# A change to a kernel

A Trainium2 kernel in Tile. Each change is traced through the code before it is run; then its result is given, and at the end why.

## The inputs

From the reference program:

~~~python
kernel_name = 'mk_gnn_ffn_d4_gnn_r16_d9afd5'
~~~

The reference program's inputs, by name, type and shape:

~~~text
x: float32 [625, 512]
src: int32 [20000]
dst: int32 [20000]
edge_type_32: int32 [20000]
edge_weight: float32 [20000]
edge_weight1: float32 [20000, 1]
L0_gnn_weight: float32 [8, 512, 512]
L0_gnn_bias: float32 [512]
L0_ffn_Wg: float32 [512, 16]
L0_ffn_bg: float32 [16]
L0_ffn_We: float32 [16, 512, 512]
L0_ffn_be: float32 [16, 512]
L1_gnn_W_conv: float32 [512, 128]
L1_gnn_b_conv: float32 [128]
L1_gnn_W_lin: float32 [128, 512]
L1_gnn_b_lin: float32 [512]
L1_ffn_gate_weight: float32 [1, 512, 8]
L1_ffn_experts: float32 [8, 512, 512]
L2_gnn_bases: float32 [8, 512, 512]
L2_gnn_w_comp: float32 [32, 8]
L2_gnn_h_bias: float32 [512]
L2_ffn_W_ih: float32 [4, 2048, 512]
L2_ffn_W_hh: float32 [4, 2048, 512]
L2_ffn_b_ih: float32 [4, 2048]
L2_ffn_b_hh: float32 [4, 2048]
L2_ffn_W_sel: float32 [4, 1536]
L2_ffn_b_sel: float32 [4]
L3_gnn_W1: float32 [512, 1024]
L3_gnn_att_src1: float32 [4, 256]
L3_gnn_att_dst1: float32 [4, 256]
L3_gnn_b1: float32 [1024]
L3_gnn_W2: float32 [1024, 1024]
L3_gnn_att_src2: float32 [4, 256]
L3_gnn_att_dst2: float32 [4, 256]
L3_gnn_b2: float32 [1024]
L3_gnn_fcW: float32 [1024, 512]
L3_gnn_fcb: float32 [512]
L3_ffn_r_w1: float32 [512, 128]
L3_ffn_r_b1: float32 [128]
L3_ffn_r_w2: float32 [128, 3]
L3_ffn_r_b2: float32 [3]
L3_ffn_wq0: float32 [512, 512]
L3_ffn_wk0: float32 [512, 512]
L3_ffn_wv0: float32 [512, 512]
L3_ffn_wo0: float32 [512, 512]
L3_ffn_wq1: float32 [512, 512]
L3_ffn_wk1: float32 [512, 256]
L3_ffn_wv1: float32 [512, 256]
L3_ffn_wo1: float32 [512, 512]
L3_ffn_wq2: float32 [512, 512]
L3_ffn_wk2: float32 [512, 64]
L3_ffn_wv2: float32 [512, 64]
L3_ffn_wo2: float32 [512, 512]
~~~

## The kernel

This version passes the check below. Parts that the changes do not touch are left out, as marked.

~~~python
from contextlib import ExitStack
import concourse.bass as bass
import concourse.tile as tile
from concourse import mybir
from concourse._compat import with_exitstack
from concourse.masks import make_identity
F32 = mybir.dt.float32
F16 = mybir.dt.float16
BF16 = mybir.dt.bfloat16
I32 = mybir.dt.int32
U32 = mybir.dt.uint32
AF = mybir.ActivationFunctionType
ALU = mybir.AluOpType
AX = mybir.AxisListType
PSUM = bass.MemoryType.PSUM
DRAM = bass.MemoryType.DRAM
N = 625
D = 512
E = 20000
P = 125
NT = N // P
DC = D // 128
EC = E // P
SPLIT = ((0, 512), (512, N))
class _Kernel:
    def __init__(self, tc, a, out):
        self.tc, self.nc, self.a, self.out = tc, tc.nc, a, out
    def row_bcast(self, ap, n, parts=P):
        return bass.AP(tensor=ap.tensor, offset=ap.offset, ap=[[0, parts], [1, n]])
    def layer_norm(self, pool):
        nc, x = self.nc, self.x
        st = pool.tile([P, NT, 6], F32, name="ln_st")
        mv = pool.tile([P, NT, 2], F32, name="ln_mv")
        rs = pool.tile([P, NT], F32, name="ln_rs")
        xn = pool.tile([P, NT, D], F32, name="ln_x")
# ... lines 36 to 46 left out
    def transpose_nodes(self, src, dst, psum):
        nc = self.nc
        for t in range(NT):
            ps = psum.tile([128, DC, P], F32, name="tr_ps")
            for c in range(DC):
                nc.tensor.transpose(ps[:, c, :], src[:, t, c * 128 : (c + 1) * 128], self.ident[:P, :P])
            nc.vector.tensor_copy(dst[:, :, t * P : (t + 1) * P], ps)
    def setup(self, ctx):
        tc, nc, a = self.tc, self.nc, self.a
        const = self.const = ctx.enter_context(tc.tile_pool(name="const", bufs=1))
        self.dram = ctx.enter_context(tc.tile_pool(name="dram", bufs=1, space=DRAM))
        self.x = const.tile([P, NT, D], F32, name="x")
        nc.sync.dma_start(self.x, a["x"].rearrange("(t p) c -> p t c", p=P))
        self.ident = const.tile([128, 128], F32, name="ident")
        make_identity(nc, self.ident)
        self.eps = const.tile([P, 1], F32, name="eps")
        nc.vector.memset(self.eps, 1e-5)
        self.ones = const.tile([128, 128], F32, name="ones")
        nc.vector.memset(self.ones, 1.0)
        self.iota = const.tile([P, N], F16, name="iota")
        nc.gpsimd.iota(self.iota, pattern=[[1, N]], base=0, channel_multiplier=0,
                       allow_small_or_imprecise_dtypes=True)
        self.node = const.tile([P, NT], F32, name="node")
        nc.gpsimd.iota(self.node, pattern=[[P, NT]], base=0, channel_multiplier=1,
                       allow_small_or_imprecise_dtypes=True)
        self.graph()
    def graph(self):
        tc, nc, a, const = self.tc, self.nc, self.a, self.const
        self.src_i = const.tile([P, EC], I32, name="src_i")
        f = {n: const.tile([P, EC], F32, name=n) for n in ("src", "dst", "type", "ew", "ew1")}
        self.src, self.dst, self.type, self.ew, self.ew1 = f.values()
        self.codes = const.tile([1, EC + 1], I32, name="codes")
        self.count = const.tile([P, NT, N], F32, name="count")
        self.deg_w = const.tile([P, NT], F32, name="deg_w")
        HI = EC - 128
        parts = ((0, 128), (128, HI))
        with tc.tile_pool(name="edges", bufs=1) as pool, tc.tile_pool(
            name="edges_ps", bufs=1, space=PSUM
        ) as psum:
            for i, (name, key) in enumerate((("dst", "dst"), ("src", "src"), ("ew", "edge_weight"),
                                             ("ew1", "edge_weight1"), ("type", "edge_type_32"))):
                integer = name in ("dst", "src", "type")
                ps = psum.tile([P, EC], F32, name=f"{name}_ps")
                if name == "dst":
                    code_ps = psum.tile([1, EC], F32, name="code_ps")
                for at, rows in parts:
                    raw = pool.tile([rows, P], I32 if integer else F32, name=f"{name}_raw{at}")
# ... lines 94 to 97 left out
                    if integer:
                        rf = pool.tile([rows, P], F32, name=f"{name}_rf{at}")
                        nc.vector.tensor_copy(rf, raw)
                    nc.tensor.transpose(ps[:, at : at + rows], rf, self.ident[:rows, :rows])
                    if name == "dst":
                        ends = pool.tile([rows, 2], F32, name=f"ends{at}")
                        tile_of = pool.tile([rows, 2], F32, name=f"tile_of{at}")
                        code = pool.tile([rows, 1], F32, name=f"code{at}")
# ... lines 106 to 123 left out
        with tc.tile_pool(name="graph", bufs=1) as pool, tc.tile_pool(
            name="graph_ps", bufs=1, space=PSUM
        ) as psum:
            w3 = pool.tile([P, EC, 3], BF16, name="w3")
            rest = pool.tile([P, EC], F32, name="w_rest")
# ... lines 129 to 133 left out
            main = [psum.tile([P, 512], F32, name=f"cnt{t}") for t in range(NT)]
            side = [psum.tile([P, 512], F32, name=f"cnt_side{i}") for i in range(2)]
# ... lines 136 to 138 left out
            s1 = pool.tile([P, NS, 640], BF16, name="src_1h")
            d1 = pool.tile([P, NS, N], BF16, name="dst_1h")
            s_dve, s_act, s_out = (tc.alloc_semaphore("graph_" + n) for n in ("dve", "act", "out"))
            DVE, ACT = nc.vector, nc.scalar
            def passes(slot, t):
                lhs = d1[:, slot, t * P : (t + 1) * P]
                yield lhs, s1[:, slot, :512], main[t]
                yield lhs, s1[:, slot, 512 : 512 + W3], tail[t]
# ... lines 147 to 163 left out
    def chunks(self, slots, ready, passes, s_out):
        tc, nc = self.tc, self.nc
        PE = nc.tensor
# ... lines 167 to 208 left out
    def gather_sum(self, table, width, index, weight, finish):
        tc, nc = self.tc, self.nc
        with tc.tile_pool(name="gather", bufs=6) as gp, tc.tile_pool(
            name="wonehot", bufs=4
        ) as oh, tc.tile_pool(name="gather_ps", bufs=1, space=PSUM) as psum:
            acc = [psum.tile([P, 512], F32, name=f"acc{t}") for t in range(NT)]
            for c in range(EC):
                m = gp.tile([P, width], F32, name="msg")
# ... lines 217 to 220 left out
                w1 = oh.tile([P, N], F32, name="dst_w")
# ... lines 222 to 228 left out
    def bias_row(self, pool, key, name="bias"):
        b = pool.tile([P, D], F32, name=name)
        self.nc.sync.dma_start(b, self.row_bcast(self.a[key], D))
        return b
    def inv_sqrt(self, pool, deg, name):
        nc = self.nc
        shape = list(deg.shape)
        r = pool.tile(shape, F32, name=name)
        pos = pool.tile(shape, F32, name=name + "_pos")
        nc.vector.tensor_scalar(r, deg, 1e-30, None, op0=ALU.max)
        nc.scalar.activation(r, r, AF.Sqrt)
        nc.vector.reciprocal(r, r)
        nc.vector.tensor_scalar(pos, deg, 0.0, None, op0=ALU.is_gt)
        nc.vector.tensor_mul(r, r, pos)
        return r
    def store(self):
        self.nc.sync.dma_start(self.out.rearrange("(t p) c -> p t c", p=P), self.x)
    def l0_gnn(self):
        tc, nc, a, x = self.tc, self.nc, self.a, self.x
        K = 8
        with ExitStack() as ctx:
            pool = ctx.enter_context(tc.tile_pool(name="ch", bufs=1))
            wp = ctx.enter_context(tc.tile_pool(name="ch_w", bufs=2))
            tp = ctx.enter_context(tc.tile_pool(name="ch_t", bufs=3))
            xn = self.layer_norm(pool)
            bias = self.bias_row(pool, "L0_gnn_bias")
            lap = pool.tile([P, NT, N], F32, name="lap")
            with tc.tile_pool(name="ch_deg", bufs=1) as dp, tc.tile_pool(
                name="ch_deg_ps", bufs=1, space=PSUM
            ) as psum:
                col = psum.tile([P, NT], F32, name="deg_col")
                row = psum.tile([P, 1024], F32, name="deg_row")
# ... lines 261 to 276 left out
            psum = ctx.enter_context(tc.tile_pool(name="ch_ps", bufs=1, space=PSUM))
            acc = [psum.tile([P, D], F32, name=f"ch_acc{t}") for t in range(NT)]
            prev, cur = None, xn
            for k in range(K):
                w = wp.tile([128, DC, D], F32, name="ch_wk")
                nc.sync.dma_start(w, a["L0_gnn_weight"][k].rearrange("(c p) o -> p c o", p=128))
                if k:
                    nxt = tp.tile([P, NT, D], F32, name="ch_x")
                    for t in range(NT):
                        ps = psum.tile([P, D], F32, name="ch_l", bufs=2)
# ... lines 287 to 296 left out
                xT = wp.tile([128, DC, N], F32, name="ch_xT")
                for t in range(NT):
                    ps = psum.tile([128, DC, P], F32, name="ch_tr")
# ... lines 300 to 310 left out
    def l0_ffn(self):
        tc, nc, a, x = self.tc, self.nc, self.a, self.x
        NE = 16
        with tc.tile_pool(name="sw", bufs=1) as pool, tc.tile_pool(
            name="sw_ps", bufs=2, space=PSUM
        ) as psum, tc.tile_pool(name="sw_ps1", bufs=1, space=PSUM) as ps1:
            wg = pool.tile([128, DC, NE], F32, name="wg")
            nc.sync.dma_start(wg, a["L0_ffn_Wg"].rearrange("(c p) e -> p c e", p=128))
            bg = pool.tile([1, NE], F32, name="bg")
            nc.sync.dma_start(bg, a["L0_ffn_bg"].rearrange("(o e) -> o e", o=1))
            xn = self.layer_norm(pool)
            mean = pool.tile([128, DC], F32, name="mean")
            pm = ps1.tile([128, DC], F32, name="mean_ps")
# ... lines 324 to 328 left out
            pl = ps1.tile([1, NE], F32, name="gate_ps")
            for c in range(DC):
                nc.tensor.matmul(pl, mean[:, c : c + 1], wg[:, c, :], start=c == 0, stop=c == DC - 1)
            sc = pool.tile([1, NE], F32, name="scores")
            st = pool.tile([1, 4], F32, name="sm")
# ... lines 334 to 338 left out
            mx = pool.tile([1, 8], F32, name="mx")
            ix = pool.tile([1, 8], U32, name="ix")
            nc.vector.max_with_indices(mx, ix, sc)
            e = nc.sync.value_load(ix[0:1, 0:1], min_val=0, max_val=NE - 1)
            w = pool.tile([128, DC, D], F32, name="we")
# ... lines 344 to 346 left out
            b = pool.tile([1, D], F32, name="be")
            nc.sync.dma_start(b, a["L0_ffn_be"][bass.ds(e, 1), :])
            pg = ps1.tile([P, 1], F32, name="gate_col")
            nc.tensor.matmul(pg, self.ones[:1, :P], mx[:, 0:1], start=True, stop=True)
            gate = pool.tile([P, 1], F32, name="gate")
            nc.vector.tensor_copy(gate, pg)
            xT = pool.tile([128, DC, N], F32, name="xT")
            self.transpose_nodes(xn, xT, psum)
            for t in range(NT):
                ps = psum.tile([P, D], F32, name="y_ps")
# ... lines 357 to 362 left out
    def l1_gnn(self):
        tc, nc, a, x = self.tc, self.nc, self.a, self.x
        H = 128
        with tc.tile_pool(name="gc", bufs=1) as pool:
            wc = pool.tile([128, DC, H], F32, name="wc")
            nc.sync.dma_start(wc, a["L1_gnn_W_conv"].rearrange("(c p) h -> p c h", p=128))
            wl = pool.tile([H, D], F32, name="wl")
            nc.sync.dma_start(wl, a["L1_gnn_W_lin"])
            bc = pool.tile([P, H], F32, name="bc")
            nc.sync.dma_start(bc, self.row_bcast(a["L1_gnn_b_conv"], H))
            bias = self.bias_row(pool, "L1_gnn_b_lin")
            table = self.dram.tile([N, H], F32, name="conv_table")
            xn = self.layer_norm(pool)
            deg = pool.tile([P, NT], F32, name="deg")
            nc.vector.tensor_scalar_add(deg, self.deg_w, 1.0)
            dinv = self.inv_sqrt(pool, deg, "dinv")
            h = pool.tile([P, NT, H], F32, name="h")
            agg = pool.tile([P, NT, H], F32, name="agg")
            with tc.tile_pool(name="gc_ps", bufs=2, space=PSUM) as psum:
                xT = pool.tile([128, DC, N], F32, name="xT")
                self.transpose_nodes(xn, xT, psum)
                for t in range(NT):
                    ps = psum.tile([P, H], F32, name="h_ps")
# ... lines 386 to 390 left out
            def finish(t, ps):
                nc.vector.tensor_add(agg[:, t, :], ps, h[:, t, :])
                nc.vector.scalar_tensor_tensor(agg[:, t, :], agg[:, t, :], dinv[:, t : t + 1], bc,
                                               op0=ALU.mult, op1=ALU.add)
            self.gather_sum(table, H, self.src_i, self.ew, finish)
            with tc.tile_pool(name="gc_ps2", bufs=2, space=PSUM) as psum, tc.tile_pool(
                name="gc2", bufs=2
            ) as p2:
                for t in range(NT):
                    pt = psum.tile([H, P], F32, name="aggT_ps")
                    nc.tensor.transpose(pt, agg[:, t, :], self.ident[:P, :P])
                    aT = p2.tile([H, P], F32, name="aggT")
                    nc.scalar.copy(aT, pt)
                    ps = psum.tile([P, D], F32, name="lin_ps")
# ... lines 405 to 407 left out
    def l1_ffn(self):
        tc, nc, a, x = self.tc, self.nc, self.a, self.x
        NE, ITERS = 8, 8
        M = N // NE
        self.rel = ExitStack()
        bpool = self.rel.enter_context(tc.tile_pool(name="bases", bufs=1))
        self.bases = bpool.tile([128, 8, DC, D], F32, name="bases")
        for b in range(8):
            nc.scalar.dma_start(self.bases[:, b], a["L2_gnn_bases"][b].rearrange("(c p) o -> p c o", p=128))
        with ExitStack() as ctx:
            pool = ctx.enter_context(tc.tile_pool(name="ec", bufs=1))
            p2 = ctx.enter_context(tc.tile_pool(name="ec2", bufs=2))
            psum = ctx.enter_context(tc.tile_pool(name="ec_ps", bufs=2, space=PSUM))
            gw = pool.tile([128, DC, NE], F32, name="gw")
            nc.sync.dma_start(gw, a["L1_ffn_gate_weight"].rearrange("h (c p) e -> p (h c) e", p=128))
            xn = self.layer_norm(pool)
            xT = pool.tile([128, DC, N], F32, name="xT")
            self.transpose_nodes(xn, xT, psum)
            g = pool.tile([P, NT, NE], F32, name="gates")
            for t in range(NT):
                ps = psum.tile([P, NE], F32, name="small_ps")
# ... lines 429 to 432 left out
            for _ in range(ITERS):
                ps = psum.tile([P, NE], F32, name="small_ps")
                for t in range(NT):
                    nc.tensor.matmul(ps, self.ones[:P, :P], g[:, t, :], start=t == 0, stop=t == NT - 1)
                rc = p2.tile([P, NE], F32, name="rc")
                nc.vector.reciprocal(rc, ps)
                nc.vector.tensor_mul(g, g, rc[:, None, :].to_broadcast([P, NT, NE]))
                rr = p2.tile([P, NT], F32, name="rr")
# ... lines 441 to 443 left out
            before = pool.tile([P, NT, N], BF16, name="before")
# ... lines 445 to 447 left out
            gt = pool.tile([P, NT, NE], F32, name="greater")
            eq = pool.tile([P, NT, NE], F32, name="equal")
            scratch = pool.tile([P, N], BF16, name="scratch")
            for e in range(NE):
                pr = psum.tile([P, 1024], F32, name="row_ps", bufs=1)
# ... lines 453 to 456 left out
                row = p2.tile([P, N], F32, name="row")
# ... lines 458 to 466 left out
            sel = pool.tile([P, NT, NE], F32, name="sel")
            nc.vector.tensor_scalar(sel, gt, float(M), None, op0=ALU.is_lt)
            free = pool.tile([P, NT, NE], F32, name="free")
# ... lines 470 to 474 left out
            for e in range(NE):
                w = p2.tile([128, DC, D], F32, name="expert")
                nc.sync.dma_start(w, a["L1_ffn_experts"][e].rearrange("(c p) o -> p c o", p=128))
                for t in range(NT):
                    ps = psum.tile([P, D], F32, name="y_ps")
# ... lines 480 to 484 left out
    def l2_gnn(self):
        tc, nc, a, x = self.tc, self.nc, self.a, self.x
        R, NB = 32, 8
        table = self.dram.tile([N * R, D], F32, name="rel_table")
        with self.rel as ctx:
            bases = self.bases
            pool = ctx.enter_context(tc.tile_pool(name="rg", bufs=1))
            p2 = ctx.enter_context(tc.tile_pool(name="rg2", bufs=2))
            p3 = ctx.enter_context(tc.tile_pool(name="rg3", bufs=3))
            comb = pool.tile([128, 128], F32, name="comb")
# ... lines 495 to 501 left out
            xT = pool.tile([128, DC, N], F32, name="xT")
            with tc.tile_pool(name="rg_ln", bufs=1) as lp, tc.tile_pool(
# ... lines 504 to 506 left out
            with tc.tile_pool(name="rg_psb", bufs=2, space=PSUM) as psb, tc.tile_pool(
                name="rg_psc", bufs=3, space=PSUM
            ) as psc:
                def products(lo):
                    hi = min(lo + 128, N)
                    y = p2.tile([128, NB, D], F32, name="by_basis")
                    for b in range(NB):
                        ps = psb.tile([128, D], F32, name="y_ps")
# ... lines 515 to 521 left out
                    yt = p2.tile([128, 8, D], F32, name="node_basis")
# ... lines 523 to 526 left out
                def relations(lo, y):
                    for n in range(lo, min(lo + 128, N), 16):
                        m = min(16, N - n)
                        yt = y[:, (n - lo) // 16]
                        h = p3.tile([128, 4, D], F32, name="h_rel")
                        for half in range(2):
                            if 8 * half >= m:
                                break
                            ps = psc.tile([128, 2, D], F32, name="h_ps")
# ... lines 536 to 560 left out
        wpool = self.cell.enter_context(tc.tile_pool(name="whh", bufs=1))
        self.whh = {s: wpool.tile([128, DC, DC, D], F32, name=f"whh{s}") for s in range(4)}
        with tc.tile_pool(name="rs", bufs=1) as pool:
            bias = self.bias_row(pool, "L2_gnn_h_bias")
            row = pool.tile([P, EC], F32, name="row_f")
            idx = pool.tile([P, EC], I32, name="row_i")
# ... lines 567 to 570 left out
            with tc.tile_pool(name="rel_in", bufs=1) as sp, tc.tile_pool(
                name="rel_ps", bufs=1, space=PSUM
            ) as psum:
                NS = 6
                acc = [psum.tile([P, D], F32, name=f"acc{t}") for t in range(NT)]
                for ps in acc:
                    nc.vector.memset(ps, 0.0)
                msg = sp.tile([P, NS, D], F32, name="msg")
                d1 = sp.tile([P, NS, N], F32, name="dst_w")
                s_dve, s_out, s_whh = (tc.alloc_semaphore("rel_" + n) for n in ("dve", "out", "whh"))
                s_msg = [tc.alloc_semaphore(f"rel_msg{i}") for i in range(NS)]
                def passes(slot, t):
                    yield d1[:, slot, t * P : (t + 1) * P], msg[:, slot, :], acc[t]
# ... lines 584 to 606 left out
    def load_set(self, s, blocks=slice(0, DC)):
        w = self.whh[s]
        return [
            self.nc.sync.dma_start(
                w[32 * j : 32 * j + 32, blocks].rearrange("n b j g -> n b (j g)"),
                self.a["L2_ffn_W_hh"][s, j].rearrange("(b n) g -> n b g", n=32)[:, blocks],
            )
            for j in range(DC)
        ]
    def l2_ffn(self):
        tc, nc, a, x = self.tc, self.nc, self.a, self.x
        S, ROW, LG = 4, 2058, 5
        with self.cell as ctx:
            gxp = self.dram.tile([N, DC, 3, ROW], BF16, name="gxp")
            bias3 = self.dram.tile([3, 4 * S * D], BF16, name="bias3")
            wl = ctx.enter_context(tc.tile_pool(name="cell_wl", bufs=1)).tile([128, 2, DC, S], F32, name="wl")
            wt = a["L2_ffn_W_sel"]
            for v in range(2):
                for j in range(DC):
                    nc.gpsimd.dma_start(
                        wl[32 * j : 32 * j + 32, v],
                        bass.AP(tensor=wt.tensor, offset=wt.offset + ((1 - v) * D + j * 128) * S,
                                ap=[[S, 32], [32 * S, DC], [1, S]]),
                    )
            with ExitStack() as gin:
                pool = gin.enter_context(tc.tile_pool(name="gin", bufs=1))
                p2 = gin.enter_context(tc.tile_pool(name="gin2", bufs=2))
                def summands(out, value, rest):
                    nc.scalar.copy(out(0), value)
                    nc.vector.tensor_sub(rest, value, out(0))
                    nc.scalar.copy(out(1), rest)
                    nc.vector.tensor_sub(out(2), rest, out(1))
                wih = a["L2_ffn_W_ih"].rearrange("(k p) (q c) -> p q k c", p=128, q=2)
                last = self.whh[S - 1].rearrange("p (i q) k n -> p i q k n", i=2)
                def load(c):
                    w = last[:, c % 2]
                    for q in range(2):
                        nc.scalar.dma_start(w[:, q], wih[:, q, :, c * D : (c + 1) * D])
                    return w
                w = load(0)
                F = 4 * S * D // 128
                bb = pool.tile([128, 2, F], F32, name="bb")
                for i, key in enumerate(("L2_ffn_b_ih", "L2_ffn_b_hh")):
                    nc.sync.dma_start(bb[:, i], a[key].rearrange("(p f) -> p f", f=F))
                b3 = pool.tile([128, 3, F], BF16, name="b3")
# ... lines 652 to 654 left out
                ones3 = pool.tile([3, P], BF16, name="ones3")
                nc.vector.memset(ones3, 1.0)
                wsel = pool.tile([128, 3, DC, S], F32, name="wsel")
# ... lines 658 to 661 left out
                wsb = pool.tile([128, 2, DC, S], BF16, name="wsb")
                identb = pool.tile([128, 128], BF16, name="identb")
                nc.vector.tensor_copy(identb, self.ident)
                bsel = pool.tile([P, S], F32, name="bsel")
                nc.gpsimd.dma_start(bsel, self.row_bcast(a["L2_ffn_b_sel"], S))
                xT = pool.tile([128, DC, N + 1], F32, name="xT")
                nc.vector.memset(xT[:, :, N:], 0.0)
                xls = pool.tile([P, NT, S, 2, LG], F32, name="xls")
                with tc.tile_pool(name="gin_ln", bufs=1) as lp, tc.tile_pool(
                    name="gin_tr", bufs=2, space=PSUM
                ) as psum:
                    self.transpose_nodes(self.layer_norm(lp), xT, psum)
                    for t in range(NT):
                        ps = psum.tile([P, S], F32, name="xl_ps")
# ... lines 676 to 678 left out
                        nc.vector.tensor_add(xls[:, t, 0, 0, :S], ps, bsel)
                nc.vector.tensor_copy(wsb, wsel[:, :2])
                for j in range(1, S):
                    nc.vector.tensor_copy(xls[:, :, j, 0, :S], xls[:, :, 0, 0, :S])
                nc.vector.memset(xls[:, :, :, 0, S:], -1e30)
                mark = pool.tile([P, NT], F32, name="mark")
                nc.vector.tensor_scalar(mark, self.node, float(N - 1), 2e30, op0=ALU.is_equal, op1=ALU.mult)
                nc.vector.tensor_scalar_add(xls[:, :, :, 1, S], mark[:, :, None].to_broadcast([P, NT, S]), -1e30)
                guess_ps = gin.enter_context(tc.tile_pool(name="gin_g", bufs=1, space=PSUM))
                nxt_ps = guess_ps.tile([P, NT, S, S], F32, name="next")
                nc.vector.memset(nxt_ps, 0.0)
                for t in range(NT):
                    for k in range(DC):
                        nc.tensor.matmul(nxt_ps[:, t], xT[:, k, t * P + 1 : (t + 1) * P + 1],
                                         wsel[:, 2, k, None, :].to_broadcast([128, S, S]),
                                         start=False, stop=False, skip_group_check=True)
                queue = []
                def cell_alone(ps, c, t):
                    g = ps.rearrange("p q (s g n) -> p q s g n", s=2, g=2)
                    sg = p2.tile([P, 2, 2, 128], BF16, name="sg")
                    th = p2.tile([P, 2, 128], BF16, name="th")
                    ch = p2.tile([P, 2, 2, 128], BF16, name="ch")
                    nc.scalar.activation(sg, g[:, :, :, 0, :], AF.Sigmoid)
                    nc.scalar.activation(th, g[:, 1, :, 1, :], AF.Tanh)
                    nc.vector.tensor_mul(ch[:, 1], sg[:, 0], th)
                    nc.scalar.activation(th, ch[:, 1], AF.Tanh)
                    nc.vector.tensor_mul(ch[:, 0], sg[:, 1], th)
                    return [ch, c, t]
                def turn(item):
                    ch, c, t = item
                    pt = guess_ps.tile([128, 2, 2, 128], BF16, name="ch_ps")
                    for v in range(2):
                        for i in range(2):
                            nc.tensor.transpose(pt[:, v, i, :P], ch[:, v, i, :], identb[:P, :P])
                    chT = p2.tile([128, 2, 2, P], BF16, name="chT")
                    nc.vector.tensor_copy(chT, pt[:, :, :, :P])
                    item[0] = chT
                def parts(item):
                    chT, c, t = item
                    for i in range(2):
                        for v in range(2):
                            nc.tensor.matmul(nxt_ps[:, t, c % 2 * 2 + i], chT[:, v, i, :], wsb[:, v, c // 2, :],
                                             start=False, stop=False, skip_group_check=True)
                psum = gin.enter_context(tc.tile_pool(name="gin_ps", bufs=3, space=PSUM))
                p3 = gin.enter_context(tc.tile_pool(name="gin3", bufs=3))
                for c in range(2 * DC):
                    b = p2.tile([3, 2, D], BF16, name="bih")
                    nc.scalar.dma_start(b, bias3.rearrange("s (q c) -> s q c", q=2)[:, :, c * D : (c + 1) * D])
                    nxt = load(c + 1) if c + 1 < 2 * DC else None
                    for t in range(NT):
                        ps = psum.tile([P, 2, D], F32, name="gx_ps")
# ... lines 730 to 739 left out
                        rest = p2.tile([P, 2, 2, 256], F32, name="rest", bufs=1)
                        o3 = p3.tile([P, 3, 2, 2, 256], BF16, name="gxo3")
                        summands(lambda q: o3[:, q].rearrange("p s q n -> p q s n"),
                                 ps.rearrange("p q (s n) -> p q s n", n=256), rest)
                        at = c % 2 * 2 * D
                        nc.sync.dma_start(gxp[t * P : (t + 1) * P, c // 2, :, at : at + 2 * D],
                                          o3.rearrange("p r s q n -> p r (s q n)"))
                    w = nxt
# ... lines 748 to 752 left out
                nc.vector.tensor_add(
                    xls[:, :, :, 1, :S], nxt_ps, bsel[:, None, None, :].to_broadcast([P, NT, S, S])
                )
                less = pool.tile([P, NT, S, 2, LG], F32, name="less")
                xl3 = pool.tile([P, 3, NT, S, 2, LG], BF16, name="xl3")
                summands(lambda q: xl3[:, q], xls, less)
                for t in range(NT):
                    for j in range(DC):
                        nc.sync.dma_start(gxp[t * P : (t + 1) * P, j, :, 4 * D :],
                                          xl3[:, :, t, j].rearrange("p q g k -> p q (g k)"))
            hist = self.recurrence(ctx, wl, gxp)
            psum = ctx.enter_context(tc.tile_pool(name="hb_ps", bufs=2, space=PSUM))
            for t in range(NT):
                ps = psum.tile([P, DC, 128], F32, name="h_ps")
# ... lines 767 to 773 left out
    def recurrence(self, ctx, wl, gxp):
        tc, nc = self.tc, self.nc
        S, ROW, LG = 4, 2058, 5
        PE, DVE, ACT, SP = nc.tensor, nc.vector, nc.scalar, nc.sync
        st = ctx.enter_context(tc.tile_pool(name="cell", bufs=1))
        psum = ctx.enter_context(tc.tile_pool(name="cell_ps", bufs=1, space=PSUM))
        f = lambda name, *shape: st.tile([128, *shape], F32, name=name)
        sd, gc, cc = f("sd", 2, DC, 2), f("gc", DC, 2), f("cc", DC, 2)
        so, tcn, h, pa = f("so", DC), f("tcn", DC), f("h", DC), f("pa", LG)
        tif, tg, to = f("tif", 256), f("tg", 128), f("to", 128)
        lm = f("lm", S, 2, DC)
        hist = f("hist", N, DC)
        mx = st.tile([2, 8], F32, name="mx")
        ix = st.tile([2, 8], U32, name="ix")
        gs = st.tile([128, ROW], BF16, name="gs")
        pick = st.tile([128, 128], BF16, name="pick")
        hot = st.tile([128, D], BF16, name="hot")
        quarter = f("quarter", DC)
        three = st.tile([128, 1 + S, 2], BF16, name="three")
        half = f("half", 2)
        IF = psum.tile([128, D], F32, name="gate_if")
        G = psum.tile([128, D], F32, name="gate_g")
        O = psum.tile([128, D], F32, name="gate_o")
        lg = psum.tile([2, D], F32, name="logits")
        idle = psum.tile([128, D], F32, name="idle")
        nc.vector.tensor_reduce(
            quarter, self.ident[:, : 3 * DC].rearrange("p (j q) -> p j q", q=3), axis=AX.X, op=ALU.add
        )
        nc.vector.tensor_copy(
            pick.rearrange("p (j r) -> p j r", r=32), quarter[:, :, None].to_broadcast([128, DC, 32])
        )
        nc.vector.memset(three, 0.0)
        nc.vector.tensor_copy(three[:, 0, 0:1], quarter[:, 0:1])
        nc.vector.tensor_copy(three[:, 1:, 1], quarter)
        nc.vector.memset(half, 0.5)
        nc.vector.memset(half[:, 0:1], 1.0)
        nc.vector.memset(pa, 0.0)
        nc.vector.memset(gs, 0.0)
        nc.vector.memset(hot, 1.0)
        for z in (sd, gc, cc):
            nc.vector.memset(z, 0.0)
        nc.vector.memset(lg[:, :8], -3.0e38)
        c = cc[:, :, 1]
        sem = lambda n: tc.alloc_semaphore("cell_" + n)
        s_gx, s_free, s_if, s_g, s_o, s_lg, s_act, s_v, s_c, s_h, s_m, s_pa, s_ix = (
            sem(n) for n in "gx free if g o lg act v c h m pa ix".split()
        )
        banks = ((IF, 0, 256, s_if), (G, 384, D, s_g), (O, 256, 384, s_o))
        def after(ins, s, value):
            return ins.wait_op(s, value, "sem-ge")
        def inputs(s, last):
            for out, lo, hi, done in banks:
                m = PE.matmul(out[:, : hi - lo], pick, gs[:, s * D + lo : s * D + hi],
                              start=True, stop=last, skip_group_check=True)
                yield m, done
        def state(s, bank):
            out, lo, hi, done = bank
            for b in range(DC):
                for j in range(DC):
                    yield PE.matmul(out[32 * j : 32 * j + 32, : hi - lo],
                                    h[:, b : b + 1].to_broadcast([128, 32]),
                                    self.whh[s][:, b, j, lo:hi], start=False, stop=b == DC - 1,
                                    skip_group_check=True)
        def busy(n, cols):
            for _ in range(n):
                PE.matmul(idle[:, :cols], hot[:, :128], hot[:, :cols], start=True, stop=True)
        def block0(t):
            return t.rearrange("p (b r) -> p b r", r=32)[:, :, 0]
        with tc.tile_critical():
# ... lines 843 to 872 left out
            with part("guess"):
                less(2, "guess01", "guess23")
            with part("guess01"):
                less(1, "guess0", "guess1")
            with part("guess23"):
                less(3, "guess2", "guess3+")
            with part("guess3+"):
                less(4, "guess3", "end")
            for s in range(S):
                with part(f"guess{s}"):
                    after(PE.matmul(lg[:, :LG], three[:, 0], gs[:, S * D : S * D + LG], start=True, stop=False),
                          s_gx, rows)
                    PE.matmul(lg[:, :LG], three[:, 1 + s], gs[:, S * D + LG :], start=False, stop=False)
                    for i, (m, _) in enumerate(inputs(s, False)):
                        if i == 0:
                            after(m, s_v, acts)
                    busy(1, 384)
                    for i, m in enumerate(state(s, banks[0])):
                        if i == 0:
                            after(m, s_h, step)
                        if i == DC - 1:
                            after(PE.matmul(lg[:, :LG], half, pa, start=False, stop=True),
                                  s_pa, step).then_inc(s_lg)
                    after(PE.reg_add(tries, tries, 1), s_ix, picks)
# ... lines 897 to 921 left out
            for t in range(N):
# ... lines 923 to 942 left out
                if t < N - 1:
                    after(DVE.max(mx, lg[:, :8]), s_lg, t + 1).then_inc(s_ix)
                    after(DVE.max_index(ix, mx, lg[:, :8]), s_ix, 2 * t + 1).then_inc(s_ix)
            for t in range(N):
                d = SP.dma_start(gs[: 3 * DC, :], gxp[t].rearrange("j q g -> (j q) g"))
# ... lines 948 to 951 left out
    def l3_gnn(self):
        tc, nc, a, x = self.tc, self.nc, self.a, self.x
        HEADS, HID = 4, 256
        HC = HEADS * HID
        with ExitStack() as ctx:
            pool = ctx.enter_context(tc.tile_pool(name="ga", bufs=1))
            p2 = ctx.enter_context(tc.tile_pool(name="ga2", bufs=2))
            xn = self.layer_norm(pool)
            cnt = pool.tile([P, NT, N], F32, name="cnt_loops")
            neg = pool.tile([P, NT, N], F32, name="neg")
# ... lines 962 to 966 left out
            fT = pool.tile([128, HC // 128, N], F32, name="fT")
            with tc.tile_pool(name="ga_tr", bufs=2, space=PSUM) as psum:
                self.transpose_nodes(xn, fT[:, :DC, :], psum)
            def layer(n, kc):
                h = pool.tile([P, NT, HC], F32, name="h")
                att = pool.tile([P, 2, HC], F32, name="att")
                nc.sync.dma_start(att[:, 0, :], self.row_bcast(a[f"L3_gnn_att_src{n}"], HC))
                nc.sync.dma_start(att[:, 1, :], self.row_bcast(a[f"L3_gnn_att_dst{n}"], HC))
                b = pool.tile([128, HC // 128], F32, name="b")
                nc.sync.dma_start(b, a[f"L3_gnn_b{n}"].rearrange("(c p) -> p c", p=128))
                al = pool.tile([P, 2, HEADS, NT], F32, name="al")
                scr = pool.tile([P, HID], F32, name="scr")
                wsrc = a[f"L3_gnn_W{n}"].rearrange("(c p) o -> p c o", p=128)
                with tc.tile_pool(name="ga_h", bufs=2, space=PSUM) as psum:
                    for lo in range(0, HC, 512):
                        w = p2.tile([128, 8, 512], F32, name="w")
                        nc.sync.dma_start(w[:, :kc], wsrc[:, :, lo : lo + 512])
                        for t in range(NT):
                            ps = psum.tile([P, 512], F32, name="h_ps")
# ... lines 986 to 997 left out
                with tc.tile_pool(name="ga_ps", bufs=2, space=PSUM) as psum:
                    for hd in range(HEADS):
                        attention(h, al, b, hd, psum)
            def attention(h, al, b, hd, psum):
                pr = psum.tile([P, 1024], F32, name="blk_ps")
# ... lines 1003 to 1007 left out
                row = p2.tile([P, N], F32, name="row")
                nc.scalar.copy(row[:, : 4 * P], pr[:, : 4 * P])
                nc.scalar.copy(row[:, 4 * P :], pr[:, 512 : 512 + P])
                m = p2.tile([P, NT], F32, name="m")
                sm = p2.tile([P, NT], F32, name="sm")
                ad = al[:, 1, hd, :]
                pT = p2.tile([P, NT, N], F32, name="pT", bufs=1)
                z = p2.tile([P, NT, N], F32, name="z", bufs=1)
# ... lines 1016 to 1032 left out
                for c in range(HID // 128):
                    cc = hd * (HID // 128) + c
                    ps = psum.tile([128, 1024], F32, name="o_ps")
# ... lines 1036 to 1043 left out
            with tc.tile_pool(name="ga_fc", bufs=2, space=PSUM) as psum:
                w = p2.tile([128, 8, 512], F32, name="w")
                nc.sync.dma_start(w, a["L3_gnn_fcW"].rearrange("(c p) o -> p c o", p=128))
                for t in range(NT):
                    ps = psum.tile([P, D], F32, name="fc_ps")
# ... lines 1049 to 1053 left out
    def transpose_square(self, src, dst, t, psum):
        nc = self.nc
        ps = psum.tile([P, 1024], F32, name="blk_ps")
        for k in range(NT):
            o = k * P if k < 4 else 512
            nc.tensor.transpose(ps[:, o : o + P], src[:, k * P : (k + 1) * P], self.ident[:P, :P])
        ts = slice(t * P, (t + 1) * P)
        nc.scalar.copy(dst[:, :4, ts], ps[:, : 4 * P].rearrange("p (k q) -> p k q", q=P))
        nc.vector.tensor_copy(dst[:, 4, ts], ps[:, 512 : 512 + P])
    def l3_ffn(self):
        tc, nc, a, x = self.tc, self.nc, self.a, self.x
        HEADS, DK, NO, RH = 8, 64, 3, 128
        with ExitStack() as ctx:
            pool = ctx.enter_context(tc.tile_pool(name="at", bufs=1))
            p2 = ctx.enter_context(tc.tile_pool(name="at2", bufs=2))
            r1 = pool.tile([128, DC, RH], F32, name="r1")
            nc.sync.dma_start(r1, a["L3_ffn_r_w1"].rearrange("(c p) h -> p c h", p=128))
            rb1 = pool.tile([RH, 1], F32, name="rb1")
            nc.sync.dma_start(rb1, a["L3_ffn_r_b1"].rearrange("(p o) -> p o", o=1))
            r2 = pool.tile([RH, NO], F32, name="r2")
            nc.sync.dma_start(r2, a["L3_ffn_r_w2"])
            rb2 = pool.tile([1, NO], F32, name="rb2")
            nc.sync.dma_start(rb2, a["L3_ffn_r_b2"].rearrange("(o e) -> o e", o=1))
            xn = self.layer_norm(pool)
            xT = pool.tile([128, DC, N], F32, name="xT")
            mean = pool.tile([128, DC], F32, name="mean")
            hid = pool.tile([RH, 1], F32, name="hid")
            sc = pool.tile([1, 8], F32, name="scores")
            st = pool.tile([1, 4], F32, name="sm")
            mx = pool.tile([1, 8], F32, name="mx")
            ix = pool.tile([1, 8], U32, name="ix")
            with tc.tile_pool(name="at_ps0", bufs=1, space=PSUM) as ps1:
                self.transpose_nodes(xn, xT, ps1)
                pm = ps1.tile([128, DC], F32, name="mean_ps")
# ... lines 1088 to 1092 left out
                ph = ps1.tile([RH, 1], F32, name="hid_ps")
# ... lines 1094 to 1096 left out
                pl = ps1.tile([1, NO], F32, name="lg_ps")
# ... lines 1098 to 1108 left out
            for name in ("wq", "wk", "wv", "wo"):
                w = pool.tile([128, DC, D], F32, name=name)
# ... lines 1111 to 1115 left out
            qT = pool.tile([128, DC, N], F32, name="qT")
            kT = pool.tile([128, DC, N], F32, name="kT")
            v = pool.tile([P, NT, D], F32, name="v")
            oT = pool.tile([128, DC, N], F32, name="oT")
            psum = ctx.enter_context(tc.tile_pool(name="at_ps", bufs=2, space=PSUM))
            for dst, w in ((qT, wq), (kT, wk)):
                for m in range(DC):
                    ps = psum.tile([128, 1024], F32, name="big_ps")
# ... lines 1124 to 1128 left out
            for t in range(NT):
                ps = psum.tile([P, 1024], F32, name="big_ps")
# ... lines 1131 to 1135 left out
            for hd in range(HEADS):
                rows, m = slice((hd % 2) * DK, (hd % 2 + 1) * DK), hd // 2
                pT = p2.tile([P, NT, N], F32, name="pT")
                for t in range(NT):
                    ps = psum.tile([P, 1024], F32, name="big_ps")
# ... lines 1141 to 1143 left out
                    sm = p2.tile([P, 4], F32, name="smx")
                    nc.vector.tensor_reduce(sm[:, 0:1], ps[:, :N], axis=AX.X, op=ALU.max)
                    nc.vector.tensor_scalar_mul(sm[:, 1:2], sm[:, 0:1], -scale)
                    p = p2.tile([P, N], F32, name="p")
# ... lines 1148 to 1152 left out
                ps = psum.tile([128, 1024], F32, name="big_ps")
# ... lines 1154 to 1158 left out
            for t in range(NT):
                ps = psum.tile([P, 1024], F32, name="big_ps")
# ... lines 1161 to 1164 left out
_STAGES = ("l0_gnn", "l0_ffn", "l1_gnn", "l1_ffn", "l2_gnn", "l2_ffn", "l3_gnn", "l3_ffn")
@with_exitstack
def kernel_body(ctx: ExitStack, tc, a, out):
    k = _Kernel(tc, a, out)
    k.setup(ctx)
    for stage in _STAGES:
        getattr(k, stage)()
    k.store()
# ... lines 1173 to 1195 left out
def kernel(**inputs):
# ... lines 1197 to 1200 left out
    for name, v in _layouts(inputs).items():
        arrays[f"in_{name}"] = v
        aps[name] = nc.dram_tensor(
            f"in_{name}", v.shape, mybir.dt.from_np(v.dtype), kind="ExternalInput"
        ).ap()
    out = nc.dram_tensor("out", (N, D), F32, kind="ExternalOutput").ap()
# ... lines 1207 to 1211 left out
~~~

## The check

Each version is built for the chip and then run in the instruction-level simulator with its race detector on. The run must end, and the outputs must be finite and agree with the reference within bounds. A version can fail by a data race, a semaphore race, a deadlock, NaN or inf, wrong values, a read of memory that it has not written, or a refusal by the build. The simulator fills memory that was never written with NaN and refuses most reads of bytes that still belong to an earlier tile. Tile gives a tile its slot at its first write; tiles of one tag take their slots in the order in which the code first writes them, while other ready work may be reordered; a deadlock over slots is found when the kernel is built.

## Change 1, to the kernel above

~~~diff
--- before.py
+++ after.py
@@ -69,6 +69,12 @@
         self.node = const.tile([P, NT], F32, name="node")
         nc.gpsimd.iota(self.node, pattern=[[P, NT]], base=0, channel_multiplier=1,
                        allow_small_or_imprecise_dtypes=True)
+        self.gxp = self.dram.tile([N, DC, 3, 2074], BF16, name="gxp")
+        zero = const.tile([P, DC - 1, 3, 26], BF16, name="zero")
+        nc.gpsimd.memset(zero, 0.0)
+        for t in range(NT):
+            for j in range(1, DC):
+                nc.gpsimd.dma_start(self.gxp[t * P : (t + 1) * P, j, :, 2048:], zero[:, j - 1])
         self.graph()
     def graph(self):
         tc, nc, a, const = self.tc, self.nc, self.a, self.const
@@ -615,9 +621,9 @@
         ]
     def l2_ffn(self):
         tc, nc, a, x = self.tc, self.nc, self.a, self.x
-        S, ROW, LG = 4, 2058, 5
+        S, ROW, LG = 4, 2074, 5
         with self.cell as ctx:
-            gxp = self.dram.tile([N, DC, 3, ROW], BF16, name="gxp")
+            gxp = self.gxp
             bias3 = self.dram.tile([3, 4 * S * D], BF16, name="bias3")
             wl = ctx.enter_context(tc.tile_pool(name="cell_wl", bufs=1)).tile([128, 2, DC, S], F32, name="wl")
             wt = a["L2_ffn_W_sel"]
@@ -666,7 +672,7 @@
                 nc.gpsimd.dma_start(bsel, self.row_bcast(a["L2_ffn_b_sel"], S))
                 xT = pool.tile([128, DC, N + 1], F32, name="xT")
                 nc.vector.memset(xT[:, :, N:], 0.0)
-                xls = pool.tile([P, NT, S, 2, LG], F32, name="xls")
+                xls = pool.tile([P, NT, 1 + S, LG], F32, name="xls")
                 with tc.tile_pool(name="gin_ln", bufs=1) as lp, tc.tile_pool(
                     name="gin_tr", bufs=2, space=PSUM
                 ) as psum:
@@ -676,14 +682,12 @@
                         for k in range(DC):
                             nc.tensor.matmul(ps, xT[:, k, t * P : (t + 1) * P], wsel[:, 2, k, :],
                                              start=k == 0, stop=k == DC - 1)
-                        nc.vector.tensor_add(xls[:, t, 0, 0, :S], ps, bsel)
+                        nc.vector.tensor_add(xls[:, t, 0, :S], ps, bsel)
                 nc.vector.tensor_copy(wsb, wsel[:, :2])
-                for j in range(1, S):
-                    nc.vector.tensor_copy(xls[:, :, j, 0, :S], xls[:, :, 0, 0, :S])
-                nc.vector.memset(xls[:, :, :, 0, S:], -1e30)
+                nc.vector.memset(xls[:, :, 0, S:], -1e30)
                 mark = pool.tile([P, NT], F32, name="mark")
                 nc.vector.tensor_scalar(mark, self.node, float(N - 1), 2e30, op0=ALU.is_equal, op1=ALU.mult)
-                nc.vector.tensor_scalar_add(xls[:, :, :, 1, S], mark[:, :, None].to_broadcast([P, NT, S]), -1e30)
+                nc.vector.tensor_scalar_add(xls[:, :, 1:, S], mark[:, :, None].to_broadcast([P, NT, S]), -1e30)
                 guess_ps = gin.enter_context(tc.tile_pool(name="gin_g", bufs=1, space=PSUM))
                 nxt_ps = guess_ps.tile([P, NT, S, S], F32, name="next")
                 nc.vector.memset(nxt_ps, 0.0)
@@ -751,15 +755,14 @@
                 for item in queue:
                     parts(item)
                 nc.vector.tensor_add(
-                    xls[:, :, :, 1, :S], nxt_ps, bsel[:, None, None, :].to_broadcast([P, NT, S, S])
+                    xls[:, :, 1:, :S], nxt_ps, bsel[:, None, None, :].to_broadcast([P, NT, S, S])
                 )
-                less = pool.tile([P, NT, S, 2, LG], F32, name="less")
-                xl3 = pool.tile([P, 3, NT, S, 2, LG], BF16, name="xl3")
-                summands(lambda q: xl3[:, q], xls, less)
-                for t in range(NT):
-                    for j in range(DC):
-                        nc.sync.dma_start(gxp[t * P : (t + 1) * P, j, :, 4 * D :],
-                                          xl3[:, :, t, j].rearrange("p q g k -> p q (g k)"))
+                less = pool.tile([P, NT, 1 + S, LG], F32, name="less")
+                xl3 = pool.tile([P, 3, NT, ROW - 4 * D], BF16, name="xl3")
+                nc.vector.memset(xl3, 0.0)
+                summands(lambda q: xl3[:, q, :, : (1 + S) * LG], xls.rearrange("p t s k -> p t (s k)"), less.rearrange("p t s k -> p t (s k)"))
+                for t in range(NT):
+                    nc.sync.dma_start(gxp[t * P : (t + 1) * P, 0, :, 4 * D :], xl3[:, :, t])
             hist = self.recurrence(ctx, wl, gxp)
             psum = ctx.enter_context(tc.tile_pool(name="hb_ps", bufs=2, space=PSUM))
             for t in range(NT):
@@ -773,7 +776,7 @@
                 )
     def recurrence(self, ctx, wl, gxp):
         tc, nc = self.tc, self.nc
-        S, ROW, LG = 4, 2058, 5
+        S, ROW, LG = 4, 2074, 5
         PE, DVE, ACT, SP = nc.tensor, nc.vector, nc.scalar, nc.sync
         st = ctx.enter_context(tc.tile_pool(name="cell", bufs=1))
         psum = ctx.enter_context(tc.tile_pool(name="cell_ps", bufs=1, space=PSUM))
@@ -789,7 +792,7 @@
         pick = st.tile([128, 128], BF16, name="pick")
         hot = st.tile([128, D], BF16, name="hot")
         quarter = f("quarter", DC)
-        three = st.tile([128, 1 + S, 2], BF16, name="three")
+        three = st.tile([128, 2, 2], BF16, name="three")
         half = f("half", 2)
         IF = psum.tile([128, D], F32, name="gate_if")
         G = psum.tile([128, D], F32, name="gate_g")
@@ -804,7 +807,7 @@
         )
         nc.vector.memset(three, 0.0)
         nc.vector.tensor_copy(three[:, 0, 0:1], quarter[:, 0:1])
-        nc.vector.tensor_copy(three[:, 1:, 1], quarter)
+        nc.vector.tensor_copy(three[:, 1, 1:], quarter[:, 0:1])
         nc.vector.memset(half, 0.5)
         nc.vector.memset(half[:, 0:1], 1.0)
         nc.vector.memset(pa, 0.0)
@@ -882,7 +885,8 @@
                 with part(f"guess{s}"):
                     after(PE.matmul(lg[:, :LG], three[:, 0], gs[:, S * D : S * D + LG], start=True, stop=False),
                           s_gx, rows)
-                    PE.matmul(lg[:, :LG], three[:, 1 + s], gs[:, S * D + LG :], start=False, stop=False)
+                    PE.matmul(lg[:, :LG], three[:, 1], gs[:, S * D + (1 + s) * LG : S * D + (2 + s) * LG],
+                              start=False, stop=False)
                     for i, (m, _) in enumerate(inputs(s, False)):
                         if i == 0:
                             after(m, s_v, acts)
~~~

### Trace

1. The hunks in order.
- `setup`: `gxp` moves here as DRAM [625, 4, 3, 2074] BF16. A new const tile `zero` [125, 3, 3, 26] gets a GpSimd memset, and 15 GpSimd DMAs go into `gxp[..., j, :, 2048:]` for j = 1..3.
- `l2_ffn`: ROW 2058 to 2074, `gxp = self.gxp`.
- `xls` becomes [125, 5, 5, 5] F32.
- The writers of `xls` are re-indexed and the three copies over j are removed.
- The add from `nxt_ps` is re-indexed. `less` is [125, 5, 5, 5], `xl3` is [125, 3, 5, 26] with a memset, `summands` gets new views, and there are 5 DMAs instead of 20, to j = 0 only.
- `recurrence`: ROW 2074, so `gs` is [128, 2074].
- `three` becomes [128, 2, 2], and its second copy changes.
- The second logits matmul in `guess{s}` gets a new stationary and a new column range. No semaphore line changes.

2. Do the widths agree? 4·D = 2048 and 2074 − 2048 = 26. The payload is (1 + S)·LG = 25, leaving one pad column. `zero[:, j - 1]` is [125, 3, 26], and `gxp[t*P:(t+1)*P, j, :, 2048:]` is [125, 3, 26]. `xl3[:, :, t]` is [125, 3, 26] against `gxp[..., 0, :, 4 * D :]`, the same shape. All are BF16, with no cast. Both methods set ROW = 2074, equal to the literal in `setup`.

3. Is every byte of `gxp` written before the recurrence loads `gxp[t]` whole?
- Columns 0..2047: the loop over c = 0..7 writes `c // 2`, `at : at + 2 * D`. c = 0 gives j 0, 0..1023; c = 1 gives j 0, 1024..2047; c = 4 gives j 2, 0..1023; c = 7 gives j 3, 1024..2047.
- Columns 2048..2073, j = 0: the five `xl3` DMAs, rows 0..124 through 500..624.
- Columns 2048..2073, j = 1..3: `setup`, first trip (t 0, j 1) rows 0..124, last trip (t 4, j 3) rows 500..624.
The three sets are disjoint and cover the tile. The `dram` pool is entered on `ctx` in `setup` and stays open to the end, and the tag `gxp` now has a single tile.

4. Is the memset of `zero` ordered before its DMAs? The Trainium skill, GPSIMD Engine Reference, warns that consecutive Pool instructions are no barrier between the Q7 cores, so program order alone does not give this. Both sit outside `tile_critical`, where Tile tracks the read after write on `zero` and places the semaphore. The neighbours on the Pool queue are the two `iota` calls, which write other tiles. Each zero DMA moves 125 × 3 = 375 runs of 52 bytes; the unchanged `wl` loads use shorter runs of 16 bytes. GpSimd touches no PSUM here. The tile costs 3·3·26·2 = 468 bytes per partition, and `gs` grows by 32; `xls` and `less` shrink from 800 to 500 bytes each, `xl3` from 1200 to 780.

5. Are the zero DMAs ordered before the loads in the critical section? The read is `SP.dma_start(gs[: 3 * DC, :], gxp[t].rearrange("j q g -> (j q) g"))`, on the same tile object that the `setup` DMAs write. The section is scheduled as one unit behind the earlier writers of the tiles it uses. That mechanism is what orders the `o3` and `xl3` DMAs as well, and it goes by tile access history, not by issuing queue. Lines 843 to 872, 897 to 921, 923 to 942 and 948 to 951 are left out. The removed copies and DMAs carried no hand-written wait.

6. Is all of `xls` written before `summands` reads it? Group 0, columns 0..3: `tensor_add(xls[:, t, 0, :S], ps, bsel)` for t = 0..4. Group 0, column 4: `memset(xls[:, :, 0, S:], -1e30)`. Groups 1..4, column 4: `tensor_scalar_add(xls[:, :, 1:, S], ...)`, shape [125, 5, 4], matching the broadcast. Groups 1..4, columns 0..3: the add from `nxt_ps`, [125, 5, 4, 4], with one PSUM input. That makes 4 + 1 + 4 + 16 = 25 values per t, the full tile.

7. Do the `summands` operands fit? `out(q)` is `xl3[:, q, :, :25]`, shape [125, 5, 25], with row step 26. `value` and `rest` are `"p t s k -> p t (s k)"` views of dense tiles, also [125, 5, 25]. Writes go copy to `out(0)`, sub to `rest`, copy to `out(1)`, sub to `out(2)`; each read follows its writer under Tile's tracking. Column 25 is written only by `nc.vector.memset(xl3, 0.0)`, which covers it before the DMA reads all 26. Starts are multiples of 2 bytes, as the Trainium skill, SBUF — State Buffer, requires of BF16. All operands are SBUF tiles from partition 0. The values ±1e30 lie within BF16 range.

8. Does `three` select the right rows? `quarter[p, j]` is the sum of `ident[p, 3j..3j+2]`, so it is 1 for p in 3j..3j+2. In `gs`, partition 3j + q holds summand q of block j. After `memset(three, 0.0)`, `three[:, 0]` is (1, 0) on partitions 0..2, and `three[:, 1, 1:]`, shape [128, 1], takes `quarter[:, 0:1]`, so `three[:, 1]` is (0, 1) on partitions 0..2. Both now read block j = 0, which is where `xl3` lands.

9. Do the column ranges give the old values? The first matmul reads 2048..2052, group 0, into row 0 of `lg` with `start=True`. The second reads 2048 + 5(1 + s) up to 2048 + 5(2 + s): s = 0 gives 2053..2057, s = 1 gives 2058..2062, s = 3 gives 2068..2072, below 2074. That is group 1 + s, built from `nxt_ps[:, t, s]`. The old code took partitions 3s..3s+2, columns 2053..2057, which was `xls[:, t, s, 1]`, from the same `nxt_ps[:, t, s]` and the same marker. The sums of three summands are identical. The moving operand is [128, 5], the output [2, 5], and the flags are unchanged.

10. Can a zero weight meet NaN? The matmuls contract over all 128 partitions, so partitions 3..11 of columns 2048..2072 are multiplied by 0. They hold the zeros from `setup`, and partitions 12..127 hold `memset(gs, 0.0)`. Every product is finite.

11. Is there another reader of the old layout? `inputs` reads `gs[:, s * D + lo : s * D + hi]`, at most column 2047, which is unaffected. The retry branch in lines 897 to 921 is left out; no printed line still uses `three[:, 1 + s]` or the open slice `S * D + LG :`. The `s_gx` wait stays on the first matmul, and the Trainium skill, TensorE: Matmul & The Clock Gate, states that matmuls start and end in program order, so the second one is covered too.

12. Weighing. No printed line shows a fault. The riskiest new access is the whole-row load of `gxp[t]` over columns 2048..2073. It is closed by the `setup` DMA `self.gxp[t * P : (t + 1) * P, j, :, 2048:]` for j = 1..3 and by `nc.vector.memset(xl3, 0.0)` for the pad column of j = 0. Residual risk lies in the left-out lines and in SBUF headroom for the 468 bytes held through the whole kernel, a total that cannot be formed. The forecast is a pass.

Verdict before the run: it passes the check (chance of passing: 86 in 100).

### Result

The version passed the check.

## Why change 1 passed

A near version produced NaN or inf:

~~~text
NonfiniteError: gxp_75 has 3 nan elements, 0.012054001928640309%
~~~

From that version to this one:

~~~diff
--- before.py
+++ after.py
@@ -759,8 +759,9 @@
                 )
                 less = pool.tile([P, NT, 1 + S, LG], F32, name="less")
-                xl3 = pool.tile([P, 3, NT, (1 + S) * LG], BF16, name="xl3")
-                summands(lambda q: xl3[:, q], xls.rearrange("p t s k -> p t (s k)"), less.rearrange("p t s k -> p t (s k)"))
-                for t in range(NT):
-                    nc.sync.dma_start(gxp[t * P : (t + 1) * P, 0, :, 4 * D : 4 * D + (1 + S) * LG], xl3[:, :, t])
+                xl3 = pool.tile([P, 3, NT, ROW - 4 * D], BF16, name="xl3")
+                nc.vector.memset(xl3, 0.0)
+                summands(lambda q: xl3[:, q, :, : (1 + S) * LG], xls.rearrange("p t s k -> p t (s k)"), less.rearrange("p t s k -> p t (s k)"))
+                for t in range(NT):
+                    nc.sync.dma_start(gxp[t * P : (t + 1) * P, 0, :, 4 * D :], xl3[:, :, t])
             hist = self.recurrence(ctx, wl, gxp)
             psum = ctx.enter_context(tc.tile_pool(name="hb_ps", bufs=2, space=PSUM))
~~~

The weakest point was the pad column of block j = 0. The recurrence loads a whole node with `SP.dma_start(gs[: 3 * DC, :], gxp[t].rearrange("j q g -> (j q) g"))`, all 2074 columns, while the logits fill only (1 + S)·LG = 25 of the 26 columns from 2048. The deciding rule comes from the check and the message: DRAM never written holds NaN, and the run stopped on NaN in `gxp`.

The near version stored only `4 * D : 4 * D + (1 + S) * LG`, columns 2048..2072. The zero DMAs in `setup` run over `range(1, DC)`, so column 2073 of j = 0 had no writer. That is one element for each of three summands per node. One node holds 4·3·2074 = 24888 elements, and 3/24888 = 0.012054%, the figure in the message. The message names no instruction; the size points to the load of `gxp[t]`, likely its first trip.

This version widens `xl3` to `ROW - 4 * D`, clears it with `nc.vector.memset(xl3, 0.0)` and stores `4 * D :`. No printed matmul reads column 2073 of `gs`; the highest is 2072. On a chip the near version would likely copy stale bytes that the printed matmuls ignore (not run).

The trace in hindsight. Steps 3 and 7 decided it: the three sets of writers cover `gxp`, and column 25 of `xl3` gets its value from the memset; step 12 named that load as the riskiest access. Step 5 rested on how Tile orders the critical section behind earlier writers and on left-out lines; step 11 rested on the left-out retry branch. The pass settles both for the simulator, and the build settles the SBUF room for the 468 bytes of `zero`.

To carry over. When a change widens or repacks a DRAM row that a later DMA loads whole, list a writer for every column of every block, pad columns included. A NaN count divided by its percentage gives the size of the access that met it.
